# A change to a kernel

A Trainium2 kernel in raw Bass for eight cores. Each change is traced through the code before it is run; then its result is given, and at the end why.

## The inputs

From the reference program:

~~~python
kernel_name = 'mk_hybrid_d1_jaxref_r8_ac3e63'
~~~

The reference program's inputs, by name, type and shape, before any split over the cores:

~~~text
L0_attn_a_x: float32 [16, 512, 128]
L0_attn_a_qkv_w: float32 [128, 384]
L0_attn_a_qkv_b: float32 [384]
L0_attn_a_out_w: float32 [128, 128]
L0_attn_a_out_b: float32 [128]
L0_attn_b_qkv_w: float32 [128, 384]
L0_attn_b_qkv_b: float32 [384]
L0_attn_b_out_w: float32 [128, 128]
L0_attn_b_out_b: float32 [128]
L0_ffn_ln_gamma: float32 [128]
L0_ffn_ln_beta: float32 [128]
L0_ffn_fc1_q: int32 [128, 512]
L0_ffn_fc1_scales: float32 [1, 512]
L0_ffn_fc1_bias: float32 [512]
L0_ffn_fc2_q: int32 [512, 128]
L0_ffn_fc2_scales: float32 [4, 128]
L0_ffn_fc2_bias: float32 [128]
~~~

## The kernel

This version passes the check below.

~~~python
from contextlib import ExitStack
import concourse.bass as bass
from concourse import mybir
from concourse.alu_op_type import AluOpType as ALU
F32 = mybir.dt.float32
BF16 = mybir.dt.bfloat16
I32 = mybir.dt.int32
ACT = mybir.ActivationFunctionType
AX_X = mybir.AxisListType.X
P = 128
CORES = 8
BATCH, TOK, D = 16, 512, 128
SEQS = BATCH // CORES
HEADS, HD = 16, 8
ROT = HD // 2
FF = 512
LAYERS = 2
ITEMS = LAYERS * SEQS
HALVES = 2 * ITEMS
R = TOK // P
HR = R // 2
HT = TOK // 2
FC = FF // P
GROUPS = 4 * HALVES
STEPS = 4 * GROUPS
TERMS = 8
MAX_TERM = TERMS - 1
MAX_PARTS = 4
MAX_ROWS = 4 * MAX_PARTS
VCOLS = 32
VROW = HEADS * VCOLS + VCOLS
SCALE = HD ** -0.5
EPS = 1e-5
PAIRS_SWAPPED = [p ^ ROT for p in range(32)]
VEC_RING, ACT_RING, PBUF = 3, 4, 4
ROPE_ON_VECTOR = (0,)
SUM_ON_VECTOR = (0, 1)
SPLIT_ON_VECTOR = (0, 1)
LOADS = ((0, 2), (2, 4), (4, 8))
PICKED = (0, 2)
PICKS = LOADS[0][1]
WARM_UP = (11, 47)
WARM_STEPS = 11
PART_DMAS = 5
LAG, GAP = 9, 8
MAX_T, O_T = 2.6, 2.85
PV_T = 1.75
V_FIRST = 3.2
BEFORE = {"ln_stat": -1, "ln_in": 1, "x_t": 1.5, "qk": 3.5, "swap": 5.5, "rope": 5.5, "rope_sum": 6.55,
          "split_hi": 9.5, "split_rest": 9.6, "first_parts": 7.7, "split_mid": 10.5, "split_lo": 12.1,
          "other_parts": 12, "stack": 13, "v": 4.5}
BY_ITEM = ("first_parts", "other_parts", "stack")
SECOND_SEQUENCE = (4, 14)
BEHIND = {"x_biased": -6, "attn_t": 2.5, "out": 4, "ln_post": 5.5, "h_t": 8.5, "fc1": 10.5, "fc1_b": 11.5,
          "silu": 11.5, "silu_b": 12.6, "x2_base": 13.5, "fc2": 13.5, "next": 17.5}
SOON = (1, 3)
BEHIND_SOON = {"x_biased": -6, "attn_t": 2, "out": 3, "ln_post": 4, "h_t": 6.5, "fc1": 7.5, "fc1_b": 8.7, "silu": 9.5,
               "silu_b": 10.5, "x2_base": 7, "fc2": 11.5, "next": 12.5}
BEFORE_SOON = {"ln_stat": -0.9, "ln_in": 0.9, "x_t": 3, "qk": 4.2, "swap": 5, "rope": 6.2, "rope_sum": 6.25,
               "split_hi": 9, "split_rest": 9.6, "first_parts": 7.5, "split_mid": 10.6, "split_lo": 11.1,
               "other_parts": 11.5, "stack": 12.5, "v": 10}
def max_step(m):
    return m + (GAP if m >= STEPS // 2 else 0)
def exp_step(e):
    return max_step(e) + LAG
def schedule():
    jobs = []
    def at(time, kind, *index):
        jobs.append((time, len(jobs), (kind,) + index))
    def before(time, kind, u):
        if kind not in BY_ITEM:
            at(time, kind, u)
        elif u % 2:
            at(time, kind, u // 2)
    def gather(time, item):
        for pair in range(PICKS if item in PICKED else 0):
            for side in (1, 0):
                at(time + pair, "pick", item, pair, side)
    at(-50, "warm_up", 0)
    for n, kind in enumerate(BEFORE):
        for u in range(2):
            before(n - 40 if kind != "v" else V_FIRST + u, kind, u)
        if kind == "x_t":
            at(n - 40, "pick_tables")
        if kind == "qk":
            at(n - 40, "warm_up", 1)
    at(-2, "prepare")
    for m in range(WARM_STEPS):
        at(max_step(m) + 0.32, "spin", "before", 2)
    at(max_step(STEPS // 2) + 0.25, "spin", "beside", 10)
    for m in range(STEPS // 2, STEPS // 2 + LAG):
        if max_step(m) > exp_step(STEPS // 2 - 1) + PV_T:
            at(max_step(m) + 0.32, "spin", "between", 2)
    last = exp_step(STEPS - 1)
    for dt in (0, 1):
        at(last + dt, "spin", "beside", 4)
    for dt, n in ((0.05, 4), (BEHIND_SOON["attn_t"] + 0.15, 3), (BEHIND_SOON["ln_post"] + 2.45, 6),
                  (BEHIND_SOON["h_t"] + 0.15, 2), (BEHIND_SOON["silu"] + 0.05, 2), (BEHIND_SOON["silu_b"] + 0.05, 6)):
        at(last + O_T + dt, "spin", "after", n)
    gather(-0.1, 0)
    for m in range(STEPS):
        at(max_step(m) + 0.3, "max", m)
        at(exp_step(m), "exp", m)
        at(exp_step(m | 1) + PV_T, "pv", m)
    for n in range(GROUPS):
        last = 4 * n + 3
        at(max_step(last) + 0.35, "split_max", n)
        at(max_step(last) + MAX_T, "max_t", n)
        if n % 2:
            at(exp_step(last) + PV_T + 0.05, "o_copy", n // 2)
            at(exp_step(last) + O_T, "o_t", n // 2)
    starts = {2 + n: SECOND_SEQUENCE[n] for n in range(2)}
    for u in range(HALVES):
        t = exp_step(16 * u + 15) + O_T
        behind = BEHIND_SOON if u in SOON else BEHIND
        for kind, dt in behind.items():
            if kind in ("fc1", "silu"):
                at(t + dt + 0.1, kind, u, 0)
            elif kind in ("fc1_b", "silu_b"):
                at(t + dt + 0.1, kind[:-2], u, 1)
            elif kind == "fc2" and u == HALVES - 2:
                at(exp_step(STEPS - 1) + O_T + BEHIND["out"] + 0.2, kind, u)
            elif kind != "next":
                at(t + dt + 0.1, kind, u)
        if u + 4 < HALVES:
            starts[u + 4] = t + behind["next"]
        else:
            at(t + BEHIND["next"] + 10, "store", u)
    for u, t in starts.items():
        for kind, dt in (BEFORE_SOON if u - 4 in SOON else BEFORE).items():
            before(t + dt + 0.1, kind, u)
            if kind == "other_parts" and u % 2:
                gather(t + dt + 0.2, u // 2)
    return [job for _, _, job in sorted(jobs)]
JOBS = schedule()
def places(uses):
    return {use: n for n, use in enumerate(use for job in JOBS for use in uses(job))}
VEC = places(lambda job: [job + (0,), job + (1,)] if job[0] == "max" else
             [job] if job[0] in ("v", "o_t", "out", "fc2") or job[0] == "pick" and job[3] == 0 else [])
ACTQ = places(lambda job: [job + (0,), job + (1,)] if job[0] == "exp" else
              [job] if job[0] in ("x_t", "qk", "max_t", "attn_t", "h_t", "fc1") or job[0] == "pick" and job[3] == 1 else [])
def term_slots(side, n):
    return slice(n, MAX_TERM, 3) if side else slice(3 * n, min(3 * n + 3, MAX_TERM))
def half_of(u):
    item, h = divmod(u, 2)
    return item, item % SEQS, item // SEQS, h
def spread(ap, n):
    return ap.unsqueeze(1).broadcast_to([ap.shape[0], n, ap.shape[1]])
def hybrid_layers(nc, x, w_attn, b_qk, b_v, b_out, gamma, beta, fc1_q, fc1_s, fc1_b, fc2_q, fc2_s, fc2_b,
                  cos_t, sin_t, ident_t, max_row_t, out):
    with ExitStack() as ctx:
        def sb(name, shape, dt=F32):
            return ctx.enter_context(nc.sbuf_tensor(name, shape, dt))
        def ps(name, shape, dt=F32):
            return ctx.enter_context(nc.psum_tensor(name, shape, dt))
        def sem(name):
            return ctx.enter_context(nc.semaphore(name))
        qk_dram = nc.dram_tensor("qk_dram", (2, P, TERMS, TOK), BF16, kind="Internal").ap()
        ident = sb("ident", [P, P])
        ident_bf = sb("ident_bf", [P, P], BF16)
        picker = sb("picker", [P, 2, 3, PICKS, P // TERMS, TERMS], BF16)
        max_row = sb("max_row", [P, 1])
        cos_sb = sb("cos_sb", [P, TOK])
        sin_sb = sb("sin_sb", [P, TOK])
        w_sb = sb("w_sb", [P, LAYERS, 4, D])
        qk_bias = sb("qk_bias", [P, LAYERS, 2])
        v_bias = sb("v_bias", [P, LAYERS, D])
        out_bias = sb("out_bias", [P, LAYERS, D])
        gamma_sb = sb("gamma_sb", [P, 1])
        beta_sb = sb("beta_sb", [P, 1])
        q1_int = sb("q1_int", [P, FF], I32)
        q2_int = sb("q2_int", [P, FC, D], I32)
        s1 = sb("s1", [P, FF])
        s2 = sb("s2", [P, FC, D])
        w1 = sb("w1", [P, FF])
        w2 = sb("w2", [P, FC, D])
        fc1_bias = sb("fc1_bias", [P, FC])
        fc2_bias = sb("fc2_bias", [P, D])
        fc2_bias_half = sb("fc2_bias_half", [P, D])
        neg_half = sb("neg_half", [P, HR])
        fill = sb("fill", [P, 2, HT], BF16)
        x_all = sb("x_all", [P, SEQS, R, D])
        stats_in = sb("stats_in", [P, 2, HR, 6])
        mv_in = sb("mv_in", [P, 2, HR, 2])
        var_in = sb("var_in", [P, 2, HR])
        rstd_in = sb("rstd_in", [P, 2, HR])
        xn = sb("xn", [P, 2, HR, D])
        xnT = sb("xnT", [P, 2, TOK])
        lin = sb("lin", [P, 2, 2, HT])
        swapped = sb("swapped", [P, 2, 2, HT])
        rope_a = sb("rope_a", [P, 2, 2, HT])
        rope_b = sb("rope_b", [P, 2, 2, HT])
        rotated = sb("rotated", [P, 2, 2, HT])
        rest = sb("rest", [P, 2, 2, HT])
        parts = sb("parts", [P, 2, 3, TOK], BF16)
        qk_stack = [sb(f"qk_stack{i}", [P, 2, HEADS // 2, TOK], BF16) for i in range(2)]
        q_stack, k_stack = [[stack[:, side] for stack in qk_stack] for side in range(2)]
        v_sb = [sb(f"v_sb{i}", [P, R, VROW]) for i in range(2)]
        neg_max = sb("neg_max", [P, 2, HR, 2, 2])
        max_parts = sb("max_parts", [P, 2, HR, 2, MAX_PARTS, 2], BF16)
        max_rest = sb("max_rest", [P, HR, 2, 2])
        max_rows = sb("max_rows", [MAX_ROWS, 2, HT], BF16)
        probs = sb("probs", [P, PBUF, 2, 2, HT])
        o_sb = sb("o_sb", [P, 2, HT])
        l_inv = sb("l_inv", [P, 2, HR, 8])
        attn = sb("attn", [P, 2, HR, D])
        attnT = sb("attnT", [P, 2, HT])
        x_biased = sb("x_biased", [P, 2, HR, D])
        x1 = sb("x1", [P, 2, HR, D])
        stats_post = sb("stats_post", [P, 2, HR, 6])
        mv_post = sb("mv_post", [P, 2, HR, 2])
        var_post = sb("var_post", [P, 2, 2, HR])
        rstd_post = sb("rstd_post", [P, 2, 2, HR])
        hn = sb("hn", [P, 2, HR, D])
        h0 = sb("h0", [P, HR, D])
        x1_h0 = sb("x1_h0", [P, HR, D])
        x2_base = sb("x2_base", [P, 2, HR, D])
        hT = sb("hT", [P, 2, HT])
        fc1_y = sb("fc1_y", [P, FC, HT])
        fc1_t = sb("fc1_t", [P, FC, HT])
        act_sb = sb("act_sb", [P, 2, FC, HT])
        vec_bank = [ps(f"vec_bank{i}", [P, TOK]) for i in range(VEC_RING)]
        act_bank = [ps(f"act_bank{i}", [P, TOK]) for i in range(ACT_RING)]
        o_bank = ps("o_bank", [P, TOK])
        ident_loaded = sem("ident_loaded")
        x_loaded = [sem(f"x_loaded{i}") for i in range(SEQS)]
        w_loaded = sem("w_loaded")
        tables_loaded = sem("tables_loaded")
        const_loaded = sem("const_loaded")
        picker_cleared = sem("picker_cleared")
        picker_ready = sem("picker_ready")
        v_cleared = sem("v_cleared")
        pool_setup = sem("pool_setup")
        fill_ready = sem("fill_ready")
        fill_written = sem("fill_written")
        ident_bf_ready = sem("ident_bf_ready")
        ffn_weights = sem("ffn_weights")
        vec_filled = sem("vec_filled")
        vec_read = sem("vec_read")
        act_filled = sem("act_filled")
        act_read = sem("act_read")
        ln_in_stat = sem("ln_in_stat")
        ln_in_rstd = sem("ln_in_rstd")
        xn_ready = sem("xn_ready")
        rope_products = [sem(f"rope_products{i}") for i in range(2)]
        swapped_ready = sem("swapped_ready")
        rope_sum = [sem(f"rope_sum{i}") for i in range(2)]
        qk_hi = [sem(f"qk_hi{i}") for i in range(2)]
        qk_split = [sem(f"qk_split{i}") for i in range(2)]
        parts_written = sem("parts_written")
        k_loaded = [sem(f"k_loaded{i}") for i in range(len(LOADS))]
        q_loaded = [sem(f"q_loaded{i}") for i in range(len(LOADS) + 1)]
        max_split = sem("max_split")
        rows_loaded = [sem(f"rows_loaded{i}") for i in range(2)]
        pv_done = sem("pv_done")
        o_copied = sem("o_copied")
        l_inverted = sem("l_inverted")
        x_biased_done = sem("x_biased_done")
        ln_post_stat = sem("ln_post_stat")
        ln_post_rstd = sem("ln_post_rstd")
        hn_ready = sem("hn_ready")
        x2_base_done = sem("x2_base_done")
        tanh_done = sem("tanh_done")
        silu_done = sem("silu_done")
        stored = sem("stored")
        block = ctx.enter_context(nc.Block())
        N_CONST, N_TABLES = 10, 3
        def x_half(seq, h):
            return x_all[:, seq, HR * h:HR * h + HR, :]
        def flat(ap):
            return ap.rearrange("p r d -> p (r d)")
        def x_ready(eng, u):
            _, seq, layer, _ = half_of(u)
            if layer == 0:
                eng.wait_ge(x_loaded[seq], 16)
            else:
                eng.wait_ge(vec_read, VEC["fc2", u - 4] + 1)
        def loads(i, item):
            gathered = i < len(LOADS) and LOADS[i][0] < PICKS
            return sum(not (gathered and n in PICKED) for n in range(item + 1))
        def stack_free(eng, item):
            if item >= 2:
                eng.wait_ge(act_filled, ACTQ["exp", 32 * (item - 1) - 1, 1] + 1)
        def v_heads(i):
            halves = v_sb[i][:, :, :].rearrange("p r (o x) -> p r o x", o=2)[:, :, :, 0:HEADS // 2 * VCOLS]
            return halves.rearrange("p r o (m c) -> p r o m c", c=VCOLS)
        def part(u, n):
            return parts[:, :, n, HT * (u % 2):HT * (u % 2) + HT]
        def rope(eng, u):
            h = u % 2
            cols = slice(HT * h, HT * h + HT)
            if u == 0:
                eng.wait_ge(tables_loaded, 16 * N_TABLES)
            eng.wait_ge(act_read, ACTQ["qk", u] + 1)
            if u >= 2:
                eng.wait_ge(rope_sum[h], u // 2)
            eng.tensor_tensor(rope_a[:, h], lin[:, h], spread(cos_sb[:, cols], 2), ALU.mult).then_inc(rope_products[h], 1)
            eng.wait_ge(swapped_ready, u + 1)
            eng.tensor_tensor(rope_b[:, h], swapped[:, h], spread(sin_sb[:, cols], 2), ALU.mult)\
                .then_inc(rope_products[h], 1)
        def rope_add(eng, u):
            h = u % 2
            eng.wait_ge(rope_products[h], 2 * (u // 2) + 2)
            if u >= 2:
                eng.wait_ge(qk_split[h], 3 * (u // 2))
            eng.tensor_tensor(rotated[:, h], rope_a[:, h], rope_b[:, h], ALU.add).then_inc(rope_sum[h], 1)
        def split_rest(eng, u):
            h = u % 2
            eng.wait_ge(qk_hi[h], u // 2 + 1)
            eng.tensor_tensor(rest[:, h], rotated[:, h], part(u, 0), ALU.subtract).then_inc(qk_split[h], 1)
        def split_lo(eng, u):
            h = u % 2
            eng.wait_ge(qk_split[h], 3 * (u // 2) + 2)
            eng.tensor_tensor(part(u, 2), rest[:, h], part(u, 1), ALU.subtract).then_inc(qk_split[h], 1)
        @block.sync
        def _(sp):
            def query_part_out(n, t, m):
                sp.dma_start(qk_dram[0, :, t:t + m, :], parts[:, 0, n:n + 1].to_broadcast([P, m, TOK]))\
                    .then_inc(parts_written, 16)
            def first_parts_out(item):
                if item:
                    for i, loaded in enumerate(k_loaded):
                        sp.wait_ge(loaded, 16 * loads(i, item - 1))
                    for i, loaded in enumerate(q_loaded):
                        sp.wait_ge(loaded, 16 * loads(i, item - 1))
                for hi in qk_hi:
                    sp.wait_ge(hi, item + 1)
                query_part_out(0, 0, 3)
                sp.dma_start(qk_dram[1, :, 6, :], parts[:, 1, 0]).then_inc(parts_written, 16)
            def other_parts_out(item):
                for split in qk_split:
                    sp.wait_ge(split, 3 * item + 2)
                query_part_out(1, 3, 3)
                for split in qk_split:
                    sp.wait_ge(split, 3 * item + 3)
                sp.dma_start(qk_dram[1, :, 0:6, :].rearrange("p (o n) t -> p o (n t)", o=2),
                             parts[:, 1].rearrange("p n t -> p (n t)").unsqueeze(1).broadcast_to([P, 2, 3 * TOK]))\
                    .then_inc(parts_written, 16)
                query_part_out(2, 6, 1)
            def stack_in(item):
                if item == 0:
                    sp.wait_ge(fill_written, 32)
                stack_free(sp, item)
                sp.wait_ge(parts_written, 16 * PART_DMAS * (item + 1))
                src = qk_dram.rearrange("w (p s d) t n -> (s d t) w p n", s=2, d=HD)
                stack = qk_stack[item % 2]
                low, high = slice(0, HT), slice(HT, TOK)
                picked = PICKS if item in PICKED else 0
                for i, (first, end) in enumerate(LOADS):
                    if first < picked:
                        continue
                    sp.dma_start(stack[:, 1, first:end, :], src[:, 1, first:end, :]).then_inc(k_loaded[i], 16)
                    sp.dma_start(stack[:, 0, first:end, low], src[:, 0, first:end, low]).then_inc(q_loaded[i], 16)
                sp.dma_start(stack[:, 0, picked:, high], src[:, 0, picked:, high]).then_inc(q_loaded[len(LOADS)], 16)
            sp.dma_start(x_all[:, 0].rearrange("p r d -> p (r d)"), x[0]).then_inc(x_loaded[0], 16)
            sp.dma_start(ident[:, :], ident_t).then_inc(ident_loaded, 16)
            sp.dma_start(w_sb[:, 0], w_attn[0]).then_inc(w_loaded, 16)
            sp.dma_start(qk_bias[:, :, :], b_qk.rearrange("l k w -> k l w")).then_inc(w_loaded, 16)
            sp.dma_start(cos_sb[:, :], cos_t).then_inc(tables_loaded, 16)
            sp.dma_start(sin_sb[:, :], sin_t).then_inc(tables_loaded, 16)
            sp.dma_start(max_row[:, :], max_row_t).then_inc(tables_loaded, 16)
            sp.dma_start(v_bias[:, :, :].rearrange("p l n -> p (l n)"), b_v.to_broadcast([P, LAYERS * D]))\
                .then_inc(w_loaded, 16)
            sp.wait_ge(fill_ready, 2)
            for s in range(2):
                sp.dma_start(qk_dram[s, :, MAX_TERM, :].rearrange("p (h n) -> p h n", h=2), spread(fill[:, s, :], 2))\
                    .then_inc(fill_written, 16)
            for seq in range(1, SEQS):
                sp.dma_start(x_all[:, seq].rearrange("p r d -> p (r d)"), x[seq]).then_inc(x_loaded[seq], 16)
            for layer in range(1, LAYERS):
                sp.dma_start(w_sb[:, layer], w_attn[layer]).then_inc(const_loaded, 16)
            for dst, src in (
                (out_bias[:, :, :].rearrange("p l n -> p (l n)"), b_out.to_broadcast([P, LAYERS * D])),
                (q1_int[:, :], fc1_q), (s1[:, :], fc1_s.to_broadcast([P, FF])),
                (q2_int[:, :, :], fc2_q.rearrange("(c p) n -> p c n", p=P)),
                (s2[:, :, :].rearrange("p c n -> p (c n)"), fc2_s.to_broadcast([P, FF])),
                (fc1_bias[:, :], fc1_b), (fc2_bias[:, :], fc2_b.to_broadcast([P, D])),
                (gamma_sb[:, :], gamma), (beta_sb[:, :], beta),
            ):
                sp.dma_start(dst, src).then_inc(const_loaded, 16)
            for job in JOBS:
                kind, u = job[0], job[1] if len(job) > 1 else None
                if kind == "first_parts":
                    first_parts_out(u)
                elif kind == "other_parts":
                    other_parts_out(u)
                elif kind == "stack":
                    stack_in(u)
                elif kind == "store":
                    _, seq, _, h = half_of(u)
                    sp.wait_ge(vec_read, VEC["fc2", u] + 1)
                    sp.dma_start(out[seq, :, HT * h:HT * h + HT], flat(x_half(seq, h))).then_inc(stored, 16)
            sp.wait_ge(stored, 16 * HALVES // LAYERS)
        @block.tensor
        def _(pe):
            def vec_slot(job):
                n = VEC[job]
                if n >= VEC_RING:
                    pe.wait_ge(vec_read, n + 1 - VEC_RING)
                return vec_bank[n % VEC_RING]
            def act_slot(use):
                n = ACTQ[use]
                if n >= ACT_RING:
                    pe.wait_ge(act_read, n + 1 - ACT_RING)
                return act_bank[n % ACT_RING]
            def transpose_half(dst, src):
                for r in range(HR):
                    mm = nc.tensor.transpose(dst[:, r * P:(r + 1) * P], src[:, r, :], ident[:, :])
                return mm
            def score_max(m):
                item, qt, a, g = m // 32, 2 * (m // 16 % 2) + m // 2 % 2, m % 2, m // 4 % 4
                for i, (first, _) in enumerate(LOADS):
                    if m % 32 == 2 * first and not (item in PICKED and first < PICKS):
                        pe.wait_ge(k_loaded[i], 16 * loads(i, item))
                        pe.wait_ge(q_loaded[i], 16 * loads(i, item))
                if m % 32 == 16:
                    pe.wait_ge(q_loaded[len(LOADS)], 16 * (item + 1))
                if item in PICKED and m % 32 < PICKS:
                    pe.wait_ge(act_read, ACTQ["pick", item, m % 32, 1] + 1)
                    pe.wait_ge(vec_read, VEC["pick", item, m % 32, 0] + 1)
                for s in range(2):
                    rows = slice(64 * s, 64 * s + 64)
                    nc.tensor.matmul(vec_slot(("max", m, s))[:, :], q_stack[item % 2][rows, 2 * g + a, qt * P:(qt + 1) * P],
                                     k_stack[item % 2][rows, 2 * g + a, :], start=True, stop=True).then_inc(vec_filled, 1)
            def score_exp(e):
                item, h, g, kc, n = e // 32, e // 16 % 2, e // 4 % 4, e % 4, e // 4
                if kc == 0:
                    pe.wait_ge(rows_loaded[n % 2], 16 * (n // 2 + 1))
                banks = [act_slot(("exp", e, s)) for s in range(2)]
                for a in range(2):
                    for s in range(2):
                        rows = slice(64 * s, 64 * s + 64)
                        mm = nc.tensor.matmul(banks[s][:, a * HT:(a + 1) * HT],
                                              k_stack[item % 2][rows, 2 * g + a, kc * P:(kc + 1) * P],
                                              q_stack[item % 2][rows, 2 * g + a, h * HT:(h + 1) * HT],
                                              start=True, stop=True)
                        if a == 1:
                            mm.then_inc(act_filled, 1)
            def weighted_sum(e):
                item, g, kc, n = e // 32, e // 4 % 4, e % 4, e // 4
                if e % 32 == 0:
                    pe.wait_ge(vec_read, VEC["v", 2 * item + 1] + 1)
                odd = n % 2
                if kc == 0 and not odd and n:
                    pe.wait_ge(o_copied, n // 2)
                pe.wait_ge(act_read, ACTQ["exp", e, 1] + 1)
                for a in range(2):
                    for s in range(2):
                        j = 2 * a + s
                        col = HEADS // 2 * VCOLS * odd + VCOLS * (4 * (g // 2) + j)
                        mm = nc.tensor.matmul(o_bank[32 * j:32 * j + 32, 0:HT], v_sb[item % 2][:, kc, col:col + VCOLS],
                                              probs[:, e % PBUF, s, a, :], start=kc == 0 and not odd,
                                              stop=kc == R - 1 and odd == 1)
                mm.then_inc(pv_done, 1)
            for job in JOBS:
                kind, u = job[0], job[1] if len(job) > 1 else None
                if kind == "warm_up":
                    pe.wait_ge(fill_ready, 2)
                    if u:
                        pe.wait_ge(act_read, ACTQ["qk", 1] + 1)
                    for _ in range(WARM_UP[u]):
                        nc.tensor.matmul(o_bank[:, :], fill[:, 0, 0:P], fill[:, :, :].rearrange("p s n -> p (s n)"),
                                         start=True, stop=True)
                elif kind == "spin":
                    _, place, count = job
                    if place == "between":
                        pe.wait_ge(o_copied, GROUPS // 4)
                    elif place == "after":
                        pe.wait_ge(o_copied, GROUPS // 2)
                    for _ in range(count):
                        if place == "beside":
                            nc.tensor.matmul(o_bank[:, HT:TOK], fill[:, 0, 0:P], fill[:, 0, :], start=False, stop=False,
                                             skip_group_check=True)
                        else:
                            nc.tensor.matmul(o_bank[:, :], fill[:, 0, 0:P], fill[:, :, :].rearrange("p s n -> p (s n)"),
                                             start=True, stop=True)
                elif kind == "pick":
                    _, item, pair, side = job
                    if job == ("pick", PICKED[0], 0, 1):
                        pe.wait_ge(picker_ready, 6)
                    for split in qk_split:
                        pe.wait_ge(split, 3 * (item + 1))
                    bank = act_slot(job) if side else vec_slot(job)
                    for n in range(3):
                        mm = nc.tensor.matmul(bank[:, :], picker[:, side, n, pair].rearrange("p a t -> p (a t)"),
                                              parts[:, side, n, :], start=n == 0, stop=n == 2)
                    mm.then_inc(act_filled if side else vec_filled, 1)
                elif kind == "max":
                    score_max(u)
                elif kind == "exp":
                    score_exp(u)
                elif kind == "pv":
                    weighted_sum(u)
                elif kind == "max_t":
                    if u == 0:
                        pe.wait_ge(ident_bf_ready, 1)
                    pe.wait_ge(max_split, 4 * (u + 1))
                    bank = act_slot(job)[:, 0:HT // 2].bitcast(BF16)
                    for r in range(HR):
                        mm = nc.tensor.transpose(bank[0:MAX_ROWS, r * P:(r + 1) * P],
                                                 max_parts[:, u % 2, r].rearrange("p s n a -> p (s n a)"), ident_bf[:, :])
                    mm.then_inc(act_filled, 1)
                elif kind == "o_t":
                    pe.wait_ge(o_copied, u + 1)
                    bank = vec_slot(job)
                    for r in range(HR):
                        mm = nc.tensor.transpose(bank[:, r * P:(r + 1) * P], o_sb[:, u % 2, r * P:(r + 1) * P],
                                                 ident[:, :])
                    mm.then_inc(vec_filled, 1)
                elif kind == "x_t":
                    if u == 0:
                        pe.wait_ge(ident_loaded, 16)
                    pe.wait_ge(xn_ready, u + 1)
                    transpose_half(act_slot(job), xn[:, u % 2]).then_inc(act_filled, 1)
                elif kind == "qk":
                    item, _, layer, h = half_of(u)
                    if item == 0:
                        pe.wait_ge(w_loaded, 48)
                    elif item == SEQS:
                        pe.wait_ge(const_loaded, 16 * N_CONST)
                    pe.wait_ge(act_read, ACTQ["x_t", u] + 1)
                    bank = act_slot(job)
                    for i in range(2):
                        mm = nc.tensor.matmul(bank[:, i * HT:(i + 1) * HT], w_sb[:, layer, i, :],
                                              xnT[:, item % 2, h * HT:(h + 1) * HT], start=True, stop=True)
                    mm.then_inc(act_filled, 1)
                elif kind == "v":
                    item, _, layer, h = half_of(u)
                    bank = vec_slot(job)
                    for r in range(HR):
                        t = (HR * h + r) * P
                        mm = nc.tensor.matmul(bank[:, r * P:(r + 1) * P], xnT[:, item % 2, t:t + P],
                                              w_sb[:, layer, 2, :], start=True, stop=True)
                    mm.then_inc(vec_filled, 1)
                elif kind == "attn_t":
                    pe.wait_ge(vec_read, VEC["o_t", 2 * u + 1] + 1)
                    transpose_half(act_slot(job), attn[:, u % 2]).then_inc(act_filled, 1)
                elif kind == "out":
                    _, _, layer, _ = half_of(u)
                    pe.wait_ge(act_read, ACTQ["attn_t", u] + 1)
                    bank = vec_slot(job)
                    for r in range(HR):
                        mm = nc.tensor.matmul(bank[:, r * P:(r + 1) * P], attnT[:, u % 2, r * P:(r + 1) * P],
                                              w_sb[:, layer, 3, :], start=True, stop=True)
                    mm.then_inc(vec_filled, 1)
                elif kind == "h_t":
                    pe.wait_ge(hn_ready, u + 1)
                    transpose_half(act_slot(job), hn[:, u % 2]).then_inc(act_filled, 1)
                elif kind == "fc1":
                    if u == 0:
                        pe.wait_ge(ffn_weights, 4)
                    pe.wait_ge(act_read, ACTQ["h_t", u] + 1)
                    bank = act_slot(job)
                    for i in range(2):
                        c = 2 * job[2] + i
                        mm = nc.tensor.matmul(bank[:, i * HT:(i + 1) * HT], w1[:, c * P:(c + 1) * P], hT[:, u % 2, :],
                                              start=True, stop=True)
                    mm.then_inc(act_filled, 1)
                elif kind == "fc2":
                    pe.wait_ge(silu_done, 2 * (u + 1))
                    bank = vec_slot(job)
                    for r in range(HR):
                        for c in range(FC):
                            mm = nc.tensor.matmul(bank[:, r * P:(r + 1) * P], act_sb[:, u % 2, c, r * P:(r + 1) * P],
                                                  w2[:, c, :], start=c == 0, stop=c == FC - 1)
                    mm.then_inc(vec_filled, 1)
        @block.scalar
        def _(act):
            for job in JOBS:
                kind, u = job[0], job[1] if len(job) > 1 else None
                if job in ACTQ:
                    act.wait_ge(act_filled, ACTQ[job] + 1)
                if kind == "exp":
                    if u >= PBUF:
                        act.wait_ge(pv_done, u + 1 - PBUF)
                    for s in range(2):
                        n = ACTQ["exp", u, s]
                        act.wait_ge(act_filled, n + 1)
                        nc.scalar.activation(probs[:, u % PBUF, s].rearrange("p a n -> p (a n)"),
                                             act_bank[n % ACT_RING][:, :], ACT.Exp, scale=SCALE).then_inc(act_read, 1)
                elif kind == "max_t":
                    if u >= 2:
                        act.wait_ge(rows_loaded[u % 2], 16 * (u // 2))
                    bank = act_bank[ACTQ[job] % ACT_RING][:, 0:HT // 2].bitcast(BF16)
                    nc.scalar.copy(max_rows[:, u % 2, :], bank[0:MAX_ROWS, :]).then_inc(act_read, 1)
                    half, g = divmod(u, 4)
                    item, _, _, h = half_of(half)
                    act.wait_ge(act_read, ACTQ[job] + 1)
                    act.dma_start(q_stack[item % 2][MAX_TERM::2 * TERMS, 2 * g:2 * g + 2, HT * h:HT * h + HT],
                                  max_rows[:, u % 2, :]).then_inc(rows_loaded[u % 2], 16)
                elif kind == "o_copy":
                    act.wait_ge(pv_done, 8 * (u + 1))
                    if u >= 2:
                        act.wait_ge(vec_filled, VEC["o_t", u - 2] + 1)
                    nc.scalar.copy(o_sb[:, u % 2, :], o_bank[:, 0:HT]).then_inc(o_copied, 1)
                elif kind == "x_t":
                    item, _, _, h = half_of(u)
                    if u >= 4:
                        act.wait_ge(vec_filled, VEC["v", u - 4] + 1)
                    nc.scalar.copy(xnT[:, item % 2, h * HT:(h + 1) * HT], act_bank[ACTQ[job] % ACT_RING][:, 0:HT])\
                        .then_inc(act_read, 1)
                elif kind == "qk":
                    _, _, layer, _ = half_of(u)
                    if u == 0:
                        act.wait_ge(w_loaded, 48)
                    if u >= 2:
                        act.wait_ge(rope_products[u % 2], 2 * (u // 2))
                    bank = act_bank[ACTQ[job] % ACT_RING]
                    for i in range(2):
                        ev = nc.scalar.activation(lin[:, u % 2, i, :], bank[:, i * HT:(i + 1) * HT], ACT.Identity,
                                                  bias=qk_bias[:, layer, i:i + 1])
                    ev.then_inc(act_read, 1)
                elif kind == "pick" and job[3] == 1:
                    _, item, pair, _ = job
                    if item == PICKED[0]:
                        act.wait_ge(tables_loaded, 16 * N_TABLES)
                    stack_free(act, item)
                    nc.scalar.activation(k_stack[item % 2][:, pair, :], act_bank[ACTQ[job] % ACT_RING][:, :], ACT.Identity,
                                         bias=max_row[:, 0:1]).then_inc(act_read, 1)
                elif kind == "split_hi":
                    if u >= 2 and u // 2 - 1 in PICKED:
                        act.wait_ge(act_filled, ACTQ["pick", u // 2 - 1, PICKS - 1, 1] + 1)
                        act.wait_ge(vec_filled, VEC["pick", u // 2 - 1, PICKS - 1, 0] + 1)
                    if u >= 2:
                        act.wait_ge(parts_written, 16 * PART_DMAS * (u // 2))
                    act.wait_ge(rope_sum[u % 2], u // 2 + 1)
                    nc.scalar.copy(part(u, 0), rotated[:, u % 2]).then_inc(qk_hi[u % 2], 1)
                elif kind == "attn_t":
                    if u >= 2:
                        act.wait_ge(vec_filled, VEC["out", u - 2] + 1)
                    nc.scalar.copy(attnT[:, u % 2, :], act_bank[ACTQ[job] % ACT_RING][:, 0:HT]).then_inc(act_read, 1)
                elif kind == "h_t":
                    if u == 0:
                        act.wait_ge(const_loaded, 16 * N_CONST)
                    if u >= 2:
                        act.wait_ge(act_filled, ACTQ["fc1", u - 2, 1] + 1)
                    nc.scalar.activation(hT[:, u % 2, :], act_bank[ACTQ[job] % ACT_RING][:, 0:HT], ACT.Identity,
                                         bias=beta_sb[:, 0:1], scale=gamma_sb[:, 0:1]).then_inc(act_read, 1)
                elif kind == "fc1":
                    pair = slice(2 * job[2], 2 * job[2] + 2)
                    if u:
                        act.wait_ge(silu_done, 2 * (u - 1) + job[2] + 1)
                    bank = act_bank[ACTQ[job] % ACT_RING]
                    for i in range(2):
                        c = 2 * job[2] + i
                        ev = nc.scalar.activation(fc1_y[:, c, :], bank[:, i * HT:(i + 1) * HT], ACT.Identity,
                                                  bias=fc1_bias[:, c:c + 1])
                    ev.then_inc(act_read, 1)
                    act.wait_ge(act_read, ACTQ[job] + 1)
                    nc.scalar.activation(fc1_t[:, pair, :], fc1_y[:, pair, :], ACT.Tanh, scale=0.5).then_inc(tanh_done, 1)
        @block.vector
        def _(dve):
            nc.vector.memset(fill[:, 0, :], 0.0).then_inc(fill_ready, 1)
            nc.vector.memset(fill[:, 1, :], 1.0).then_inc(fill_ready, 1)
            def ln_stats(stats, mean_var, src, u, stat):
                for r in range(HR):
                    st = nc.vector.bn_stats(stats[:, u % 2, r, :], src[:, r, :])
                st.then_inc(stat, 1)
                dve.wait_ge(stat, 2 * u + 1)
                for r in range(HR):
                    ag = nc.vector.bn_aggr(mean_var[:, u % 2, r, :], stats[:, u % 2, r, :])
                ag.then_inc(stat, 1)
            for job in JOBS:
                kind, u = job[0], job[1] if len(job) > 1 else None
                bank = None
                if job in VEC:
                    dve.wait_ge(vec_filled, VEC[job] + 1)
                    bank = vec_bank[VEC[job] % VEC_RING]
                if kind == "max":
                    n, qt, a = u // 4, u // 2 % 2, u % 2
                    if u % 4 == 0 and n >= 2:
                        dve.wait_ge(max_split, 4 * (n - 1))
                    for s in range(2):
                        place = VEC["max", u, s]
                        dve.wait_ge(vec_filled, place + 1)
                        nc.vector.tensor_reduce(neg_max[:, n % 2, qt, s:s + 1, a], vec_bank[place % VEC_RING][:, :], AX_X,
                                                ALU.max, negate=True).then_inc(vec_read, 1)
                elif kind == "pick" and job[3] == 0:
                    _, item, pair, _ = job
                    stack_free(dve, item)
                    nc.vector.tensor_copy(q_stack[item % 2][:, pair, :], bank[:, :]).then_inc(vec_read, 1)
                elif kind == "pick_tables":
                    dve.wait_ge(ident_loaded, 16)
                    dve.wait_ge(picker_cleared, 1)
                    for side in range(2):
                        for n in range(3):
                            dst = picker[:, side, n, :, :, term_slots(side, n)]
                            nc.vector.tensor_copy(dst, ident[:, 0:PICKS * P // TERMS].rearrange("p (a w) -> p a w", a=PICKS)
                                                  .unsqueeze(3).broadcast_to(list(dst.shape))).then_inc(picker_ready, 1)
                elif kind == "v":
                    item, _, layer, h = half_of(u)
                    if u == 0:
                        dve.wait_ge(v_cleared, 4)
                        dve.wait_ge(w_loaded, 48)
                    if item >= 2:
                        dve.wait_ge(pv_done, 32 * (item - 1))
                    for r in range(HR):
                        ev = nc.vector.tensor_tensor(
                            v_heads(item % 2)[:, HR * h + r, :, :, 0:HD],
                            bank[:, r * P:(r + 1) * P].rearrange("p (o m d) -> p o m d", o=2, d=HD),
                            v_bias[:, layer, :].rearrange("p (o m d) -> p o m d", o=2, d=HD), ALU.add)
                    ev.then_inc(vec_read, 1)
                elif kind == "o_t":
                    half, g = divmod(u, 2)
                    rows = bank[:, 0:HT].rearrange("p (r j c) -> p r j c", r=HR, c=VCOLS // 2)
                    if g == 0 and half >= 2:
                        dve.wait_ge(act_filled, ACTQ["attn_t", half - 2] + 1)
                    nc.vector.reciprocal(l_inv[:, u % 2], rows[:, :, :, HD]).then_inc(l_inverted, 1)
                    dve.wait_ge(l_inverted, u + 1)
                    nc.vector.tensor_tensor(
                        attn[:, half % 2, :, 64 * g:64 * g + 64].rearrange("p r (j d) -> p r j d", d=HD),
                        rows[:, :, :, 0:HD], l_inv[:, u % 2].unsqueeze(3).broadcast_to([P, HR, 8, HD]), ALU.mult)\
                        .then_inc(vec_read, 1)
                elif kind == "out":
                    dve.wait_ge(x_biased_done, u + 1)
                    if u >= 2:
                        dve.wait_ge(x2_base_done, 3 * (u - 1))
                    nc.vector.tensor_tensor(flat(x1[:, u % 2]), bank[:, 0:HT], flat(x_biased[:, u % 2]), ALU.add)\
                        .then_inc(vec_read, 1)
                    dve.wait_ge(vec_read, VEC[job] + 1)
                    ln_stats(stats_post, mv_post, x1[:, u % 2], u, ln_post_stat)
                elif kind == "ln_post":
                    dve.wait_ge(ln_post_rstd, 4 * u + 2)
                    if u >= 2:
                        dve.wait_ge(act_filled, ACTQ["h_t", u - 2] + 1)
                    for r in range(HR):
                        nm = nc.vector.tensor_scalar(hn[:, u % 2, r, :], x1[:, u % 2, r, :], mv_post[:, u % 2, r, 0:1],
                                                     rstd_post[:, u % 2, 1, r:r + 1], ALU.subtract, ALU.mult)
                    nm.then_inc(hn_ready, 1)
                elif kind == "silu":
                    i = job[2]
                    pair = slice(2 * i, 2 * i + 2)
                    dve.wait_ge(tanh_done, 2 * u + i + 1)
                    if i == 0 and u >= 2:
                        dve.wait_ge(vec_filled, VEC["fc2", u - 2] + 1)
                    nc.vector.scalar_tensor_tensor(
                        out=act_sb[:, u % 2, pair, :].rearrange("p c n -> p (c n)"),
                        in0=fc1_t[:, pair, :].rearrange("p c n -> p (c n)"), scalar=1.0,
                        in1=fc1_y[:, pair, :].rearrange("p c n -> p (c n)"),
                        op0=ALU.add, op1=ALU.mult).then_inc(silu_done, 1)
                elif kind == "fc2":
                    _, seq, _, h = half_of(u)
                    dve.wait_ge(x2_base_done, 3 * (u + 1))
                    nc.vector.tensor_tensor(flat(x_half(seq, h)), bank[:, 0:HT], flat(x2_base[:, u % 2]), ALU.add)\
                        .then_inc(vec_read, 1)
                elif kind == "ln_stat":
                    _, seq, _, h = half_of(u)
                    x_ready(dve, u)
                    if u >= 2:
                        dve.wait_ge(xn_ready, u - 1)
                    ln_stats(stats_in, mv_in, x_half(seq, h), u, ln_in_stat)
                elif kind == "ln_in":
                    _, seq, _, h = half_of(u)
                    dve.wait_ge(ln_in_rstd, 2 * (u + 1))
                    if u >= 2:
                        dve.wait_ge(act_filled, ACTQ["x_t", u - 2] + 1)
                    for r in range(HR):
                        nm = nc.vector.tensor_scalar(xn[:, u % 2, r, :], x_all[:, seq, HR * h + r, :],
                                                     mv_in[:, u % 2, r, 0:1], rstd_in[:, u % 2, r:r + 1],
                                                     ALU.subtract, ALU.mult)
                    nm.then_inc(xn_ready, 1)
                elif kind == "swap":
                    h = u % 2
                    dve.wait_ge(act_read, ACTQ["qk", u] + 1)
                    if u >= 2:
                        dve.wait_ge(rope_products[h], 2 * (u // 2))
                    nc.vector.stream_shuffle(swapped[:, h].rearrange("p w t -> p (w t)"),
                                             lin[:, h].rearrange("p w t -> p (w t)"), PAIRS_SWAPPED)\
                        .then_inc(swapped_ready, 1)
                elif kind == "split_mid":
                    h = u % 2
                    dve.wait_ge(qk_split[h], 3 * (u // 2) + 1)
                    nc.vector.tensor_copy(part(u, 1), rest[:, h]).then_inc(qk_split[h], 1)
                elif kind == "rope" and u in ROPE_ON_VECTOR:
                    rope(nc.vector, u)
                elif kind == "rope_sum" and u in SUM_ON_VECTOR:
                    rope_add(nc.vector, u)
                elif kind == "split_rest" and u in SPLIT_ON_VECTOR:
                    split_rest(nc.vector, u)
                elif kind == "split_lo" and u in SPLIT_ON_VECTOR:
                    split_lo(nc.vector, u)
                elif kind == "prepare":
                    dve.wait_ge(ident_loaded, 16)
                    nc.vector.tensor_copy(ident_bf[:, :], ident[:, :]).then_inc(ident_bf_ready, 1)
        @block.gpsimd
        def _(pool):
            nc.gpsimd.memset(neg_half[:, :], -0.5).then_inc(pool_setup, 1)
            nc.gpsimd.memset(picker[:, :, :, :, :, :], 0.0).then_inc(picker_cleared, 1)
            for i in range(2):
                nc.gpsimd.memset(max_parts[:, i, :, :, MAX_PARTS - 1, :], 0.0).then_inc(pool_setup, 1)
            pool.wait_ge(pool_setup, 3)
            def clear_v():
                for i in range(2):
                    nc.gpsimd.memset(v_sb[i][:, :, :], 0.0).then_inc(v_cleared, 1)
                pool.wait_ge(v_cleared, 2)
                for i in range(2):
                    for o in range(2):
                        ones = nc.gpsimd.memset(v_heads(i)[:, :, o, :, HD:HD + 1], 1.0)
                    ones.then_inc(v_cleared, 1)
            for job in JOBS:
                kind, u = job[0], job[1] if len(job) > 1 else None
                if kind == "ln_stat":
                    pool.wait_ge(ln_in_stat, 2 * (u + 1))
                    if u >= 2:
                        pool.wait_ge(xn_ready, u - 1)
                    nc.gpsimd.tensor_scalar(var_in[:, u % 2], mv_in[:, u % 2, :, 1], EPS, None, ALU.add)\
                        .then_inc(ln_in_rstd, 1)
                    pool.wait_ge(ln_in_rstd, 2 * u + 1)
                    nc.gpsimd.tensor_tensor(rstd_in[:, u % 2], var_in[:, u % 2], neg_half[:, :], ALU.pow)\
                        .then_inc(ln_in_rstd, 1)
                    if u == 1:
                        clear_v()
                elif kind == "rope" and u not in ROPE_ON_VECTOR:
                    rope(nc.gpsimd, u)
                elif kind == "rope_sum" and u not in SUM_ON_VECTOR:
                    rope_add(nc.gpsimd, u)
                elif kind == "split_rest" and u not in SPLIT_ON_VECTOR:
                    split_rest(nc.gpsimd, u)
                elif kind == "split_lo" and u not in SPLIT_ON_VECTOR:
                    split_lo(nc.gpsimd, u)
                elif kind == "prepare":
                    pool.wait_ge(const_loaded, 16 * N_CONST)
                    nc.gpsimd.tensor_scalar(w1[:, :], q1_int[:, :], -128.0, None, ALU.add).then_inc(ffn_weights, 1)
                    nc.gpsimd.tensor_scalar(w2[:, :, :], q2_int[:, :, :], -128.0, 0.25, ALU.add, ALU.mult)\
                        .then_inc(ffn_weights, 1)
                    nc.gpsimd.tensor_scalar(fc2_bias_half[:, :], fc2_bias[:, :], 0.5, None, ALU.mult)
                    pool.wait_ge(ffn_weights, 2)
                    nc.gpsimd.tensor_tensor(w1[:, :], w1[:, :], s1[:, :], ALU.mult).then_inc(ffn_weights, 1)
                    nc.gpsimd.tensor_tensor(w2[:, :, :], w2[:, :, :], s2[:, :, :], ALU.mult).then_inc(ffn_weights, 1)
                elif kind == "split_max":
                    n = 4 * u
                    part, whole = max_parts[:, u % 2], neg_max[:, u % 2]
                    pool.wait_ge(vec_read, VEC["max", n + 3, 1] + 1)
                    if u >= 2:
                        pool.wait_ge(act_filled, ACTQ["max_t", u - 2] + 1)
                    nc.gpsimd.tensor_copy(part[:, :, :, 0, :], whole).then_inc(max_split, 1)
                    pool.wait_ge(max_split, n + 1)
                    nc.gpsimd.tensor_tensor(max_rest[:, :, :, :], whole, part[:, :, :, 0, :], ALU.subtract)\
                        .then_inc(max_split, 1)
                    pool.wait_ge(max_split, n + 2)
                    nc.gpsimd.tensor_copy(part[:, :, :, 1, :], max_rest[:, :, :, :]).then_inc(max_split, 1)
                    pool.wait_ge(max_split, n + 3)
                    nc.gpsimd.tensor_tensor(part[:, :, :, 2, :], max_rest[:, :, :, :], part[:, :, :, 1, :],
                                            ALU.subtract).then_inc(max_split, 1)
                elif kind == "x_biased":
                    _, seq, layer, h = half_of(u)
                    if u == 0:
                        pool.wait_ge(const_loaded, 16 * N_CONST)
                    x_ready(pool, u)
                    if u >= 2:
                        pool.wait_ge(vec_read, VEC["out", u - 2] + 1)
                    nc.gpsimd.tensor_tensor(x_biased[:, u % 2], x_half(seq, h), spread(out_bias[:, layer, :], HR), ALU.add)\
                        .then_inc(x_biased_done, 1)
                elif kind == "ln_post":
                    var, terms = mv_post[:, u % 2, :, 1], var_post[:, u % 2]
                    pool.wait_ge(ln_post_stat, 2 * (u + 1))
                    nc.gpsimd.tensor_scalar(terms[:, 1], var, 1.0 + EPS, EPS * EPS, ALU.mult, ALU.add)\
                        .then_inc(ln_post_rstd, 1)
                    pool.wait_ge(ln_post_rstd, 4 * u + 1)
                    nc.gpsimd.tensor_tensor(rstd_post[:, u % 2, 1], terms[:, 1], neg_half[:, :], ALU.pow)\
                        .then_inc(ln_post_rstd, 1)
                    nc.gpsimd.tensor_scalar(terms[:, 0], var, EPS, None, ALU.add).then_inc(ln_post_rstd, 1)
                    pool.wait_ge(ln_post_rstd, 4 * u + 3)
                    nc.gpsimd.tensor_tensor(rstd_post[:, u % 2, 0], terms[:, 0], neg_half[:, :], ALU.pow)\
                        .then_inc(ln_post_rstd, 1)
                elif kind == "x2_base":
                    if u == 0:
                        pool.wait_ge(ffn_weights, 4)
                    pool.wait_ge(ln_post_rstd, 4 * (u + 1))
                    for r in range(HR):
                        nm = nc.gpsimd.tensor_scalar(h0[:, r, :], x1[:, u % 2, r, :], mv_post[:, u % 2, r, 0:1],
                                                     rstd_post[:, u % 2, 0, r:r + 1], ALU.subtract, ALU.mult)
                    nm.then_inc(x2_base_done, 1)
                    pool.wait_ge(x2_base_done, 3 * u + 1)
                    nc.gpsimd.tensor_tensor(x1_h0[:, :, :], x1[:, u % 2], h0[:, :, :], ALU.add).then_inc(x2_base_done, 1)
                    pool.wait_ge(x2_base_done, 3 * u + 2)
                    if u >= 2:
                        pool.wait_ge(vec_read, VEC["fc2", u - 2] + 1)
                    nc.gpsimd.tensor_tensor(x2_base[:, u % 2], x1_h0[:, :, :], spread(fc2_bias_half[:, :], HR), ALU.add)\
                        .then_inc(x2_base_done, 1)
def kernel(**inputs):
    import numpy as np
    from concourse import bacc
    from concourse.bass_utils import run_bass_kernel_spmd
    a = {n: np.asarray(v) for n, v in inputs.items()}
    cols = (np.arange(HEADS)[:, None] * HD + np.concatenate([np.arange(i, HD, 2) for i in range(2)])[None]).ravel()
    heads = np.arange(HEADS).reshape(2, 2, 4)
    v_cols = (heads.transpose(1, 0, 2).reshape(HEADS, 1) * HD + np.arange(HD)[None]).ravel()
    o_rows = (heads.transpose(0, 2, 1).reshape(HEADS, 1) * HD + np.arange(HD)[None]).ravel()
    w_attn, b_qk, b_v, b_out = [], [], [], []
    for n in ("L0_attn_a", "L0_attn_b"):
        w, wo, b = a[f"{n}_qkv_w"], a[f"{n}_out_w"], a[f"{n}_qkv_b"]
        q, k, v = w[:, 0:D], w[:, D:2 * D], w[:, 2 * D:3 * D]
        w_attn.append(np.stack([q[:, cols], k[:, cols], v[:, v_cols], wo[o_rows]], axis=1))
        b_qk.append(np.stack([b[0:D][cols], b[D:2 * D][cols]], axis=1))
        b_v.append(b[2 * D:3 * D][v_cols])
        b_out.append(a[f"{n}_out_b"])
    freqs = (np.float32(10000.0) ** (np.arange(0, HD, 2.0, dtype=np.float32) / HD)).astype(np.float32)
    angles = np.arange(TOK, dtype=np.float32)[:, None] * freqs[None, :]
    order = (np.arange(P)[None, :] * R + np.arange(R)[:, None]).ravel()
    cos, sin = np.cos(angles)[order].T, np.sin(angles)[order].T
    cos_t = np.tile(np.concatenate([cos, cos]), (HEADS, 1)).astype(np.float32)
    sin_t = np.tile(np.concatenate([-sin, sin]), (HEADS, 1)).astype(np.float32)
    x = a["L0_attn_a_x"].reshape(CORES, SEQS, P, R * D)
    shared = {
        "w_attn": np.stack(w_attn), "b_qk": np.stack(b_qk), "b_v": np.concatenate(b_v)[None], "b_out": np.concatenate(b_out)[None],
        "gamma": a["L0_ffn_ln_gamma"].reshape(D, 1), "beta": a["L0_ffn_ln_beta"].reshape(D, 1),
        "fc1_q": a["L0_ffn_fc1_q"], "fc1_s": a["L0_ffn_fc1_scales"].reshape(1, FF),
        "fc1_b": a["L0_ffn_fc1_bias"].reshape(FC, P).T,
        "fc2_q": a["L0_ffn_fc2_q"], "fc2_s": a["L0_ffn_fc2_scales"].reshape(1, FC * D),
        "fc2_b": a["L0_ffn_fc2_bias"].reshape(1, D),
        "cos_t": cos_t, "sin_t": sin_t, "ident_t": np.eye(P, dtype=np.float32),
        "max_row_t": (np.arange(P) % TERMS == MAX_TERM).astype(np.float32)[:, None],
    }
    shared = {f"in_{n}": np.ascontiguousarray(v) for n, v in shared.items()}
    maps = [{"in_x": np.ascontiguousarray(x[core]), **shared} for core in range(CORES)]
    nc = bacc.Bacc("TRN2", target_bir_lowering=False, num_devices=1)
    args = [nc.dram_tensor(n, v.shape, mybir.dt.from_np(v.dtype), kind="ExternalInput").ap() for n, v in maps[0].items()]
    args.append(nc.dram_tensor("out_0", (SEQS, P, R * D), F32, kind="ExternalOutput").ap())
    nc.disable_value_cache = True
    hybrid_layers(nc, *args)
    r = run_bass_kernel_spmd(nc, maps, core_ids=list(range(CORES)))
    return np.concatenate([res["out_0"] for res in r.results]).reshape(BATCH, TOK, D)
~~~

## The check

Each version is built for the chip and then run in the instruction-level simulator with its race detector on. The run must end, and the outputs must be finite and agree with the reference within bounds. A version can fail by a data race, a semaphore race, a deadlock, NaN or inf, wrong values, a read of memory that it has not written, or a refusal by the build. The simulator fills memory that was never written with NaN and refuses most reads of bytes that still belong to an earlier tile.

## Change 1, to the kernel above

~~~diff
--- before.py
+++ after.py
@@ -42,8 +42,8 @@
 WARM_UP = (11, 47)
 WARM_STEPS = 11
 PART_DMAS = 5
-LAG, GAP = 9, 8
-MAX_T, O_T = 2.6, 2.85
+LAG, GAP = 8, 9
+MAX_T, O_T = 1.6, 2.85
 PV_T = 1.75
 V_FIRST = 3.2
 BEFORE = {"ln_stat": -1, "ln_in": 1, "x_t": 1.5, "qk": 3.5, "swap": 5.5, "rope": 5.5, "rope_sum": 6.55,
~~~

### Trace

1. Hunk by hunk.
   - `LAG, GAP = 9, 8` becomes `8, 9`: the times built from `exp_step` in the first half of the steps and from `max_step` in the second half move, touching the job order, `o_bank`, the rings and the spin list.
   - `MAX_T` 2.6 becomes 1.6: `max_t` moves one step earlier, touching `act_bank` order, `max_rows` and `rows_loaded`.

2. Numbers. HALVES=8, GROUPS=32, STEPS=128. Before the change, exp_step(63)=72, max_step(64)=72 and exp_step(127)=144. After it, exp_step(63)=71, max_step(64)=73 and exp_step(127)=144. Ring places come from `places(...)` over the new JOBS, so slot waits follow the new order on every engine.

3. Does the earlier `max_t` come before something it needs? Group n has its last `max` at 4n+3.3, `split_max` at 4n+3.35, `max_t` at 4n+4.6 and its first exp at 4n+8. PE waits `pe.wait_ge(max_split, 4 * (u + 1))`, and exp waits `pe.wait_ge(rows_loaded[n % 2], 16 * (n // 2 + 1))`. The row DMA overwrites q rows only after the group's maxima were reduced. The order producer, transpose, DMA, exp stands for n=0, 15 and 31, so this closes.

4. Does the `probs` ring of 4 deadlock? exp e is at e+8, and pv e-4 is at most at e-3+8+1.75 = e+6.75. The wait `act.wait_ge(pv_done, u + 1 - PBUF)` is therefore met by earlier jobs. The layer-1 chains keep their order: fc2 of half 3 at 85.45 precedes `ln_stat` of half 7 at 85.55. `stack` of item 3 at about 98.95 precedes max 96 at 105. No cycle appears.

5. Do the "before" spins write over the first PV group? They write all of `o_bank` with start=True at m+0.32 for m=0..10, the last at 10.32. The first pv is at exp_step(1)+1.75 = 10.75. The spins all come first, though only 0.43 of a step remains.

6. "between" spins: the condition is max_step(m) > 72.75, so m=64..71 are all kept, at 73.32 to 80.32. Each waits `pe.wait_ge(o_copied, GROUPS // 4)` = 8. `o_copy` 7 is at 72.80 on Scalar, and the first pv of the second half is at exp_step(65)+1.75 = 83.75. These are guarded on both sides.

7. "beside" at the middle: `at(max_step(STEPS // 2) + 0.25, "spin", "beside", 10)`. It writes `o_bank[:, HT:TOK]`, and the PE branch has waits only for "between" and "after". What covers "beside"?
   - Old order: time 72.25, while pv 62 and 63 stood at 73.75. The spin was inside the open group: `o_copy` 6 had been waited on at pv 56 (`pe.wait_ge(o_copied, n // 2)`, 7), and `o_copy` 7 needs pv_done 64, which comes later on PE. Nothing read the bank then.
   - New order: time 73.25, while pv 62 and 63 are at 71+1.75 = 72.75 and `o_copy` 7 is at 72.80. The spin now follows the pv that releases `act.wait_ge(pv_done, 8 * (u + 1))` with value 64.

8. Does any PE job between 72.75 and 73.25 wait on `o_copied` 8 or a consequence of it? `o_t` 7 is at 73.85 and max 64 at 73.30. The last exp of the first half is at 71, fc2 of half 2 at 71.45, and half 6 starts at 74.45. The interval holds no such PE job. Ten matmuls of 256 columns issue straight behind pv 63, without a wait.

9. Scalar meanwhile runs `nc.scalar.copy(o_sb[:, u % 2, :], o_bank[:, 0:HT])`. The columns differ, but `o_bank` is [128, 512] fp32, exactly one 2 KiB bank, and both accesses cover all four quadrants. The Trainium skill's page on PSUM says that two engines on the same bank and quadrant at one time collide even at disjoint columns; a semaphore must guard the bank. Here neither order is enforced: the copy waits on pv 63, not on the spin, and the spin waits on nothing from Scalar.

10. Remaining places. The final "beside" spins at 144 and 145 precede pv 126 and 127 at 145.75, inside a group whose opening pv 120 waited on `o_copied` 15; safe. "after" spins wait for 16. The numbers stay right in the simulator, since `fill[:, 0]` is zero and the copied columns are untouched.

11. Forecast: the only fault found is the unguarded PE write of `o_bank` beside Scalar's `o_copy` 7, a PSUM bank conflict. Nothing earlier should stop the run. The doubt is whether disjoint columns of one bank are reported.

Verdict before the run: it fails with a data race (chance of passing: 12 in 100).

### Result

The version failed with a data race.

~~~text
PsumBankConflict: PSUM bank conflict (core 0): Activation READ(o_bank) and the earlier PE WRITE(o_bank) both use PSUM bank 7, partitions 0-31, and nothing orders them: the earlier instruction is PE instruction #890 and engine Activation is only synchronized with PE instructions through #880.
Prior Instruction I-1572 :  PE Matmult out=[dt.float32@o_bank_set+256:[[512, 128], [1, 256]]] in=[dt.bfloat16@fill_set:[[512, 128], [1, 256]], dt.bfloat16@fill_set:[[512, 128], [1, 128]]] start_tensor_calc=False stop_tensor_calc=False tile_size=(128, 128) tile_position=(0, 0) 
Current Instruction I-3443 : ACT TensorCopy wait:S[vec_filled]>=133 out=[dt.float32@o_sb_set+256:[[512, 128], [1, 256]]] in=[dt.float32@o_bank_set:[[512, 128], [1, 256]]]  update:S[o_copied]++1
  Fi
~~~

## Trying a fix

Step 7 found it: the waiting copy is Activation's `o_copy` 7 (vec_filled 133 is `o_t` 5), PE #881 to #890 are the ten "beside" matmuls at 73.25, and #880 ends pv 63. Repair: issue them before pv 62, as before the change, inside the open group.

~~~diff
--- before.py
+++ after.py
@@ -88,5 +88,5 @@
     for m in range(WARM_STEPS):
         at(max_step(m) + 0.32, "spin", "before", 2)
-    at(max_step(STEPS // 2) + 0.25, "spin", "beside", 10)
+    at(exp_step(STEPS // 2 - 1) + 0.25, "spin", "beside", 10)
     for m in range(STEPS // 2, STEPS // 2 + LAG):
         if max_step(m) > exp_step(STEPS // 2 - 1) + PV_T:
~~~

The ten matmuls move to 71.25, after pv 61 at 70.75 and before pv 62 at 72.75. `o_copy` 6 was awaited at pv 56, and `o_copy` 7 needs pv 63, so both copies are ordered. The final "beside" spins at 144 and 145 still precede pv 126. No semaphore count or ring place changes. The remaining risk is a fault elsewhere in the new order that this message hid. Chance of passing: 92 in 100.

The patched version passed the check.

The run confirms that ten "beside" matmuls placed at 71.25, ahead of pv 62, leave nothing for the check to report; the patched version was not run on a chip. It cures the fault with a real order and keeps every constant of change 1. What it gives up is the filler's place at 73.25, right before `max` 64. A wait for `o_copied` 8 ahead of the late spin would be another place to mend.

## Why change 1 failed

The deciding rule stands on the Trainium skill's PSUM page: accesses of two engines to one bank and quadrant must be ordered, disjoint columns included. Before the change the spin came ahead of pv 63 on PE, so the count of 64 in `pv_done` covered the spin as well. That page measured collisions on trn2 with error status 1004 and wrong reads, so a chip is exposed whenever the two overlap.

The trace in hindsight. Steps 7 to 9 decided it, and they hold. The doubt left in step 11, whether disjoint columns of a bank are reported, is settled by the message. The claim in step 10 that the numbers stay right was not run to the end on the failing version. The patched version passed with both changed lines of change 1 in place, so the check found no second fault behind this one.

To carry over. When a schedule constant moves filler matmuls that write a PSUM bank without a wait, recompute whether they still follow the wait for the other engine's previous read of that bank and precede the matmul whose increment releases its next one. If they come after that matmul, they need a wait for that read. Disjoint columns in the same quadrants give no protection.
